# A change to a kernel

A Trainium2 kernel in raw Bass. Each change is traced through the code before it is run; then its result is given, and at the end why.

## The inputs

The reference program's inputs, by name, type and shape:

~~~text
L0_attn_hidden_states: float32 [1, 2048, 512]
L0_attn_q_w: float32 [512, 512]
L0_attn_q_b: float32 [512]
L0_attn_k_w: float32 [512, 512]
L0_attn_k_b: float32 [512]
L0_attn_v_w: float32 [512, 512]
L0_attn_v_b: float32 [512]
L0_attn_o_w: float32 [512, 512]
L0_attn_o_b: float32 [512]
L0_ffn_sw1: float32 [256, 512]
L0_ffn_swg: float32 [256, 512]
L0_ffn_sw2: float32 [512, 256]
L0_ffn_rw1: float32 [16, 256, 128]
L0_ffn_rwg: float32 [16, 256, 128]
L0_ffn_rw2: float32 [16, 128, 256]
L0_ffn_Wg: float32 [16, 512]
L0_ffn_Wdown: float32 [128, 512]
L0_ffn_Wup: float32 [512, 128]
L0_ffn_biases: float32 [16]
L1_attn_w_qkv: float32 [512, 1536]
L1_attn_w_out: float32 [512, 512]
L1_attn_q_gamma: float32 [32]
L1_attn_k_gamma: float32 [32]
L1_ffn_w_router: float32 [512]
L1_ffn_wq: float32 [512, 2048]
L1_ffn_bq: float32 [2048]
L1_ffn_wk: float32 [512, 1024]
L1_ffn_bk: float32 [1024]
L1_ffn_wv: float32 [512, 1024]
L1_ffn_bv: float32 [1024]
L1_ffn_wo: float32 [2048, 512]
L1_ffn_w_gate: float32 [512, 2048]
L1_ffn_w_up: float32 [512, 2048]
L1_ffn_w_down: float32 [2048, 512]
L1_ffn_ln1_w: float32 [512]
L1_ffn_ln2_w: float32 [512]
~~~

## The kernel

This version passes the check below. Parts that the changes do not touch are left out, as marked.

~~~python
from contextlib import ExitStack
import numpy as np
import concourse.bass as bass
from concourse import mybir
P = 128
F32 = mybir.dt.float32
F32R = mybir.dt.float32r
BF16 = mybir.dt.bfloat16
U32 = mybir.dt.uint32
I32 = mybir.dt.int32
ALU = mybir.AluOpType
ACT = mybir.ActivationFunctionType
AX = mybir.AxisListType.X
T = 2048
D = 512
NT = T // P
NC = D // P
TB = 512
NB = T // TB
BT = TB // P
# ... lines 21 to 32 left out
def raw(ap):
    return ap.bitcast(F32)
class Chain:
    def __init__(self, eng, sem):
        self.eng, self.sem, self.n = eng, sem, 0
# ... lines 38 to 41 left out
def mm3(pe, out, parts, start=True, stop=True, **kw):
    last = None
    for n, ((ah, al), (bh, bl)) in enumerate(parts):
        end = n == len(parts) - 1
        pe.matmul(out, ah, bh, start=start and n == 0, stop=False, **kw)
        pe.matmul(out, ah, bl, start=False, stop=False, **kw)
        last = pe.matmul(out, al, bh, start=False, stop=stop and end, **kw)
    return last
def mm32(pe, out, parts, start=True, stop=True, **kw):
    last = None
    for n, (a, b) in enumerate(parts):
        last = pe.matmul(out, a, b, start=start and n == 0, stop=stop and n == len(parts) - 1, **kw)
# ... lines 54 to 57 left out
    def sb(self, name, shape, dt=F32):
        return self.stack.enter_context(self.nc.sbuf_tensor(self.tag + name, shape, dt))
# ... lines 60 to 98 left out
class SplitWeights:
    def __init__(self, G, M, tag, jobs, cols=1024, ring=2, stage=None, first=0, held=0):
# ... lines 101 to 121 left out
    def high(self, act, first=0, end=None):
        for n in range(first, len(self.pieces) if end is None else end):
            hi = self.pieces[n][0]
            if n >= self.held:
                act.wait_ge(self.w_in[n % self.ring], 16 * ((n - self.held) // self.ring + 1))
            act.activation(hi, self.at(n), ACT.Copy).then_inc(self.w_hi, 1)
    def low(self, dve, first=0, end=None):
        for n in range(first, len(self.pieces) if end is None else end):
            hi, lo = self.pieces[n][:2]
            dve.wait_ge(self.w_hi, n + 1)
            dve.tensor_tensor(lo, self.at(n), raw(hi), ALU.subtract).then_inc(self.w_lo, 1)
    def ready(self, pe, job):
        pe.wait_ge(self.w_lo, self.upto[job])
def stage_keys(nc, G, I, S, weights):
    x_in = [G.sem(f"a_x_in{g}") for g in range(NB)]
    var_ready, sd_ready, rstd_ready, xn_ready, xt_ready, hi_ready, lo_ready = (
# ... lines 138 to 144 left out
    G.wt_out = G.sem("kv_wtout")
    RING = 4
# ... lines 147 to 150 left out
    X, xTh, xTl, pss = G.X, G.xTh, G.xTl, G.ps
    with ExitStack() as stack:
        M = Memory(nc, stack, "kv_")
        stats, mv = M.sb("stats", [P, NT, 6]), M.sb("mv", [P, NT, 2])
        ve, sd, rstd, shift = (M.sb(n, [P, NT]) for n in ("ve", "sd", "rstd", "shift"))
        xn = M.sb("xn", [P, RING, D])
# ... lines 157 to 202 left out
            def transposes(t):
                pe.wait_ge(xn_ready, t + 1)
                if t >= 2:
                    pe.wait_ge(lo_ready, t - 1)
                for c in range(NC):
                    last = pe.transpose(pss[XT[t % 2]][:, c * P:(c + 1) * P],
                                        xn[:, t % RING, c * P:(c + 1) * P], G.ident[:, :])
                last.then_inc(xt_ready, 1)
# ... lines 211 to 268 left out
        def _(act):
# ... lines 270 to 279 left out
            def high(t):
                act.wait_ge(xt_ready, t + 1)
                act.activation(xTh[:, :, t * P:(t + 1) * P], turned(t), ACT.Copy).then_inc(hi_ready, 1)
# ... lines 283 to 328 left out
        def _(dve):
# ... lines 330 to 340 left out
            def scales(g):
                cols = slice(g * BT, (g + 1) * BT)
                dve.wait_ge(sd_ready, g + 1)
                chain.done(dve.reciprocal(rstd[:, cols], sd[:, cols]))
                dve.scalar_tensor_tensor(shift[:, cols], mv[:, cols, 0], -1.0, rstd[:, cols], ALU.mult, ALU.mult
                                         ).then_inc(rstd_ready, 1)
            def low(t):
                dve.wait_ge(hi_ready, t + 1)
                cols = slice(t * P, (t + 1) * P)
                dve.tensor_tensor(xTl[:, :, cols], turned(t), raw(xTh[:, :, cols]), ALU.subtract).then_inc(lo_ready, 1)
# ... lines 351 to 415 left out
        G.sum_of = sum_of
def wait(eng, sem, value):
    if not isinstance(value, int) or value > 0:
        eng.wait_ge(sem, value)
# ... lines 420 to 424 left out
def stage_experts(nc, G, I, S):
# ... lines 426 to 428 left out
    t_done, h_done, hh_done, hl_done, down_done = (G.sem("ex_" + n) for n in ("t", "h", "hh", "hl", "down"))
# ... lines 430 to 432 left out
    RING = 4
    LATE = 3
    with ExitStack() as stack:
        M = Memory(nc, stack, "ex_")
# ... lines 437 to 447 left out
        G.acc = acc
# ... lines 449 to 518 left out
        def _(act):
# ... lines 520 to 532 left out
            def high(i, k):
                n = i * 2 * U + k
                act.wait_ge(h_done, n + 1)
                wait(act, down_done, n - RING + 1)
                act.activation(hh[:, k % RING, :], h[:, k % RING, :], ACT.Copy).then_inc(hh_done, 1)
# ... lines 538 to 554 left out
        def _(pool):
            def split(i, e):
                n = i * 2 + e
                pool.wait_ge(w_hi, n + 1)
                pool.tensor_tensor(wl[:, e % 2, :], ws[:, e % 2, :], raw(wh[:, e % 2, :]), ALU.subtract).then_inc(w_lo, 1)
            def low(i, k):
                n = i * 2 * U + k
                pool.wait_ge(hh_done, n + 1)
                wait(pool, down_done, n - RING + 1)
                pool.tensor_tensor(hl[:, k % RING, :], h[:, k % RING, :], raw(hh[:, k % RING, :]), ALU.subtract
                                   ).then_inc(hl_done, 1)
# ... lines 566 to 573 left out
        def _(dve):
# ... lines 575 to 580 left out
            for b in range(NB):
                cols = slice(b * TB, (b + 1) * TB)
                dve.wait_ge(xl_hi, b + 1)
                dve.tensor_tensor(xll[:, cols], acc[b][:, :], raw(xlh[:, cols]), ALU.subtract).then_inc(xl_lo, 1)
            def weigh(i, k):
# ... lines 586 to 591 left out
                dve.scalar_tensor_tensor(rw[:, k % 2, :], gate[k % 2][:, :], 0.0, wb[:, par, b * TB:(b + 1) * TB],
                                         ALU.max, ALU.mult).then_inc(rw_done, 1)
            def hidden(i, k):
# ... lines 595 to 597 left out
                wait(dve, hl_done, n - RING + 1)
                dve.tensor_tensor(h[:, k % RING, :], up[k % 2][:, :], tt[:, k % 2, :], ALU.mult).then_inc(h_done, 1)
# ... lines 600 to 609 left out
def stage_attend0(nc, G, I):
# ... lines 611 to 614 left out
    G.u_mm = G.sem("o0_u_mm")
    acc_hi, acc_lo = G.sem("at_acc_hi"), G.sem("at_acc_lo")
    with ExitStack() as stack:
        M = Memory(nc, stack, "at_")
# ... lines 619 to 645 left out
        def _(pe):
            def queries(b, groups):
                cols = slice(b * TB, (b + 1) * TB)
                for g in groups:
# ... lines 650 to 652 left out
                    mm3(pe, G.ps[4 + n % 2][:, :], [((qh[:, c * D + g * P:c * D + (g + 1) * P], ql[:, c * D + g * P:c * D + (g + 1) * P]),
                                                 (G.xTh[:, c, cols], G.xTl[:, c, cols])) for c in range(NC)]).then_inc(q_mm, 1)
# ... lines 655 to 670 left out
            def attend(b, groups):
                for g in groups:
# ... lines 673 to 683 left out
                    mm3(pe, value_bank(n), [((kvh[:, g, :], kvl[:, g, :]), feature(n))]).then_inc(a_mm, 1)
# ... lines 685 to 712 left out
        def _(act):
            for b in range(NB):
                act.activation(G.acch[:, b * TB:(b + 1) * TB], G.acc[b][:, :], ACT.Copy).then_inc(acc_hi, 1)
# ... lines 716 to 718 left out
            def high(n):
                act.wait_ge(qp_done, n + 1)
                wait(act, a_mm, n - NC + 1)
                act.activation(feature(n)[0], G.X[:, n, :], ACT.Copy).then_inc(qh_done, 1)
# ... lines 723 to 735 left out
            for b in range(NB):
# ... lines 737 to 741 left out
                for g in range(NC):
# ... lines 743 to 747 left out
                    act.activation(zs[:, n % 2, :], G.ps[n % 2][:, :], ACT.Copy).then_inc(zs_sb, 1)
# ... lines 749 to 753 left out
        def _(pool):
            pool.tensor_copy(kvh[:, :, :], G.kvb[:, :, :]).then_inc(kv_hi, 1)
# ... lines 756 to 762 left out
            pool.tensor_tensor(kvl[:, :, :], G.kvb[:, :, :], raw(kvh[:, :, :]), ALU.subtract).then_inc(kv_lo, 1)
            pool.memset(pair32[:, :, :], 0.0).then_inc(pair_done, 1)
            pool.memset(second4[:, :], -1.0).then_inc(second_done, 1)
            pairs = pair32[:, :, :].rearrange("p (a b) (j d) -> p a b j d", b=2, d=HD)
# ... lines 767 to 776 left out
            for n in range(UN):
                pool.wait_ge(qh_done, n + 1)
                hi, lo = feature(n)
                pool.tensor_tensor(lo, G.X[:, n, :], raw(hi), ALU.subtract).then_inc(ql_done, 1)
        @block.vector
        def _(dve):
            chain = Chain(dve, link)
            for b in range(NB):
                cols = slice(b * TB, (b + 1) * TB)
                dve.wait_ge(acc_hi, b + 1)
                dve.tensor_tensor(G.accl[:, cols], G.acc[b][:, :], raw(G.acch[:, cols]), ALU.subtract).then_inc(acc_lo, 1)
# ... lines 788 to 794 left out
            for b in range(NB):
# ... lines 796 to 805 left out
                dve.scalar_tensor_tensor(zz[:, b % 2, :], raw(zh[:, :]), second[:, :], zi[:, :], ALU.mult, ALU.add
# ... lines 807 to 809 left out
                for g in range(NC):
                    n = b * NC + g
                    if b == NB - 1 and 1 <= g <= 2:
                        weights.low(dve, cuts[b] + g - 1, cuts[b] + g)
                    dve.wait_ge(a_mm, n + 1)
                    dve.wait_ge(zs_sb, n + 1)
                    dve.tensor_tensor(G.X[:, n, :], value_bank(n), zs[:, n % 2, :], ALU.mult).then_inc(at_done, 1)
                if b < NB - 1:
                    weights.low(dve, cuts[b], cuts[b + 1])
def stage_output0(nc, G, I, S):
    names = ("r", "t", "h", "hh", "hl", "ath", "atl", "o_mm", "x1")
    r_done, t_done, h_done, hh_done, hl_done, ath_done, atl_done, o_mm, x1_done = (G.sem("o0_" + n) for n in names)
    u_mm = G.u_mm
    x_in = [G.sem(f"o0_x_in{n}") for n in range(2)]
# ... lines 824 to 834 stand in the diff
        jobs = []
        for name, src, cols in (("sw2", "sw2T", 2 * D), ("up", "wupT", D)):
# ... lines 837 to 844 left out
        r = [G.kvb[:, :, :].rearrange("p g n -> p (g n)"), M.sb("r", [P, TB])[:, :]]
        xr = M.sb("xr", [P, 2, D])
# ... lines 847 to 854 stand in the diff
            return w[name][0][:, a:a + n], w[name][1][:, a:a + n]
        def split(b, g):
            cols = slice(b * TB, (b + 1) * TB)
            return G.xTh[:, g, cols], G.xTl[:, g, cols]
# ... lines 859 to 866 stand in the diff
            return [2 * (b + 1) + k] if b + 1 < NB and k < 2 else []
        def pieces_at(b, k):
            return [(QUERIES, QUERIES + 1), (QUERIES + 2,), (QUERIES + 3,), ()][k] if b == NB - 1 else ()
# ... lines 870 to 876 stand in the diff
                sp.dma_start(xr[:, t % 2, :], I["x"][t * P:(t + 1) * P, :]).then_inc(x_in[t % 2], 16)
            def store(t):
                sp.wait_ge(xn_ready, t + 1)
# ... lines 880 to 888 stand in the diff
                sp.dma_start(G.stage[:, n % NC, :], I["w_qkv"][c * P:(c + 1) * P, D:2 * D]).then_inc(k_in, 16)
            load_x(0)
            load_x(1)
            for t in range(NT):
                if t >= 1:
                    store(t - 1)
                if 1 <= t < NT - 1:
# ... lines 896 to 913 stand in the diff
            def biased(t):
                pool.wait_ge(x_in[t % 2], 16 * (t // 2 + 1))
                pool.tensor_tensor(xr[:, t % 2, :], xr[:, t % 2, :], ob[:, :], ALU.add).then_inc(xb_done, 1)
            def residual(t):
                pool.wait_ge(xn_ready, t + 1)
                pool.tensor_tensor(G.X[:, t, :], G.X[:, t, :], xn[:, t % RING, :], ALU.add).then_inc(res_ready, 1)
# ... lines 920 to 928 left out
        def _(pe):
            def shared(b):
                cols = slice(b * TB, (b + 1) * TB)
                for half in range(2):
# ... lines 933 to 941 stand in the diff
                            for c in range(NC)]).then_inc(u_mm, 1)
            def output(t):
# ... lines 944 to 947 left out
                wait(pe, x1_done, t - 1)
                if t == 0:
                    pe.wait_ge(h_done, 1)
                rows = slice(k * P, (k + 1) * P)
# ... lines 952 to 954 left out
                mm3(pe, G.ps[4 + t % 2][:, :], parts).then_inc(o_mm, 1)
            def transposes(t):
                pe.wait_ge(xn_ready, t + 1)
                if t < 2:
                    pe.wait_ge(h_done, 3)
                wait(pe, lo_ready, t - 1)
                for c in range(NC):
# ... lines 962 to 994 stand in the diff
            for b in range(NB):
# ... lines 996 to 998 left out
                    weights.ready(pe, 1)
# ... lines 1000 to 1016 stand in the diff
                act.wait_ge(u_mm, 2 * n + 1)
# ... lines 1018 to 1021 left out
            def highs(n):
                b, half = n // 2, n % 2
                act.wait_ge(h_done, n + 1)
                wait(act, o_mm, (b - 1) * BT)
                act.activation(hsh[:, b % 2, half, :], r[n % 2], ACT.Copy).then_inc(hh_done, 1)
            def attended(b, groups):
                act.wait_ge(u_mm, 4 * (b + 1))
                for g in groups:
                    act.activation(split(b, g)[0], G.X[:, b * NC + g, :], ACT.Copy).then_inc(ath_done, 1)
            def normal(t):
                act.wait_ge(var_ready, t + 1)
# ... lines 1033 to 1038 stand in the diff
                act.activation(xn[:, t % RING, :], G.X[:, t, :], ACT.Identity, bias=shift[:, t % 2:t % 2 + 1],
                               scale=rstd[:, t % 2:t % 2 + 1]).then_inc(xn_ready, 1)
            def high(t):
# ... lines 1042 to 1052 stand in the diff
            highs(0)
            attended(0, (2, 3))
            highs(1)
            rectified(2)
            weights.high(act, 0, QUERIES)
# ... lines 1058 to 1068 stand in the diff
                for n in pieces_at(b, k):
                    act.wait_ge(u_mm, 4 * NB)
# ... lines 1071 to 1078 stand in the diff
            def gated(n):
                dve.wait_ge(t_done, n + 1)
                dve.wait_ge(u_mm, 2 * n + 2)
                dve.tensor_tensor(r[n % 2], G.ps[gate_bank(n) + 1][:, :], r[n % 2], ALU.mult).then_inc(h_done, 1)
            def lows(n):
                b, half = n // 2, n % 2
                dve.wait_ge(hh_done, n + 1)
                dve.tensor_tensor(hsl[:, b % 2, half, :], r[n % 2], raw(hsh[:, b % 2, half, :]), ALU.subtract
                                  ).then_inc(hl_done, 1)
            def attended(b, groups):
                for g in groups:
                    dve.wait_ge(ath_done, b * NC + g + 1)
                    hi, lo = split(b, g)
                    dve.tensor_tensor(lo, G.X[:, b * NC + g, :], raw(hi), ALU.subtract).then_inc(atl_done, 1)
            def total(t):
# ... lines 1094 to 1096 left out
                dve.tensor_tensor(G.X[:, t, :], G.ps[4 + t % 2][:, :], xr[:, t % 2, :], ALU.add).then_inc(x1_done, 1)
            def variance(t):
                dve.wait_ge(x1_done, t + 1)
# ... lines 1100 to 1103 left out
            def scales(t):
                s = slice(t % 2, t % 2 + 1)
                wait(dve, xn_ready, t - 1)
                dve.wait_ge(sd_ready, t + 1)
                chain.done(dve.reciprocal(rstd[:, s], sd[:, :]))
                dve.scalar_tensor_tensor(shift[:, s], mv[:, 0:1], -1.0, rstd[:, s], ALU.mult, ALU.mult
                                         ).then_inc(rstd_ready, 1)
            def low(t):
                dve.wait_ge(hi_ready, t + 1)
# ... lines 1113 to 1122 stand in the diff
            lows(0)
            attended(0, (2, 3))
            lows(1)
# ... lines 1126 to 1148 stand in the diff
                for n in pieces_at(b, k):
# ... lines 1150 to 1163 stand in the diff
        w = {n: (M.sb(n + "h", [P, NC * D], F32R), M.sb(n + "l", [P, NC * D], F32R)) for n in "kv"}
        w["q"] = G.qw[:, 0, :], G.qw[:, 1, :]
# ... lines 1166 to 1169 left out
        sq = M.sb("sq", [P, 2, D])
        ms, sd, rs = (M.sb(n, [P, 2, H0]) for n in ("ms", "sd", "rs"))
# ... lines 1172 to 1177 stand in the diff
        @block.sync
        def _(sp):
            def first_pair(b):
                for k in range(2):
                    sp.wait_ge(qk_out[k], 64 * (2 * b + 2))
                cols = slice(b * TB, (b + 1) * TB)
                for dst, which in ((G.q0, 0), (G.k0, 1)):
                    for n, part in enumerate((0, which, 1 - which)):
                        sp.dma_start(raw(dst[n * HD:(n + 1) * HD, :, cols]),
                                     S.qk[which, part, 0:2 * HD, cols].rearrange("(h d) t -> d h t", h=2)
                                     ).then_inc(first_in, 16)
            weights.load(sp, NC, None)
            for t in range(NT):
                rows = slice(t * P, (t + 1) * P)
                sp.wait_ge(v_sb, t + 1)
                sp.dma_start(S.v[:, :, t, :].rearrange("r p n -> p r n"),
                             vs[:, t % 2, :, :].rearrange("p (r h) n -> p r (h n)", h=2)).then_inc(v_out[t % 2], 16)
                sp.wait_ge(hl_done, 2 * (t + 1))
                for k in range(2):
# ... lines 1197 to 1208 stand in the diff
                cols = slice(t * P, (t + 1) * P)
                return G.xTh[:, c, cols], G.xTl[:, c, cols]
            def product(t, n, bank):
                return mm3(pe, G.ps[bank], [(x(t, c), (w[n][0][:, c * D:(c + 1) * D], w[n][1][:, c * D:(c + 1) * D]))
                                            for c in range(NC)])
            def transposes(t):
# ... lines 1215 to 1220 stand in the diff
            def queries(t):
                if t >= 2:
                    pe.wait_ge(qn_done, 2 * (t - 2) + 1)
                    product(t, "q", 2 * (t % 2)).then_inc(q_mm, 1)
            def keys(t):
                if t >= 2:
                    pe.wait_ge(qn_done, 2 * (t - 2) + 2)
                if t == 0:
                    for c in range(NC):
                        pe.wait_ge(weights.w_lo, c + 1)
                        last = mm3(pe, G.ps[1], [(x(0, c), (w["k"][0][:, c * D:(c + 1) * D], w["k"][1][:, c * D:(c + 1) * D]))],
# ... lines 1232 to 1235 left out
            def values(t):
                if t == 0:
# ... lines 1238 to 1243 stand in the diff
            transposes(0)
            for t in range(2, NT):
# ... lines 1246 to 1252 left out
        def _(act):
            def high(t):
                for k in range(2):
                    act.wait_ge(yt_mm, 2 * t + k + 1)
                    if t >= 2:
                        act.wait_ge(qk_out[t % 2], 64 * (t // 2))
                    act.activation(yh[:, t % 2, k, :, :], G.ps[6 + k].rearrange("p (g n) -> p g n", g=NC),
                                   ACT.Copy).then_inc(hh_done, 1)
            def squares(t, k):
                if k == 1:
                    act.wait_ge(k_mm, t + 1)
                elif t >= 2:
# ... lines 1265 to 1270 left out
            def value(t):
                act.wait_ge(v_mm, t + 1)
                if t >= 2:
# ... lines 1274 to 1279 stand in the diff
            root(0)
            act.wait_ge(ones_done, 1)
            for t in range(1, NT):
# ... lines 1283 to 1287 left out
                high(t - 1)
# ... lines 1289 to 1291 left out
            high(NT - 1)
        @block.gpsimd
        def _(pool):
            for k, n in enumerate(("cos32", "sin32")):
                pool.dma_start(cs[k], I[n].rearrange("(t p) d -> p t d", p=P)).then_inc(tab_in, 16)
            for k, n in enumerate(("q_gamma", "k_gamma")):
                for m in range(2):
                    pool.dma_start(gam[:, k, m, :], I[n][m, :].partition_broadcast(P)).then_inc(tab_in, 16)
            pool.memset(vs[:, :, :, HD:2 * HD], 1.0).then_inc(ones_done, 1)
            pool.wait_ge(tab_in, 96)
            for k in range(2):
                for m in range(2):
                    last = pool.tensor_tensor(tab[:, k, m, :, :], cs[m],
                                              gam[:, k, m, :].unsqueeze(1).to_broadcast([P, NT, HD]), ALU.mult)
            last.then_inc(tables, 1)
            pool.wait_ge(tables, 1)
            for t in range(NT):
                for k in range(2):
                    pool.wait_ge(qn_done, 2 * t + k + 1)
                    wait(pool, y_done, 2 * (t - 1) + k + 1)
                    pool.tensor_tensor(t1[:, k, :].rearrange("p (h d) -> p h d", h=H0),
                                       qn[:, k, :].rearrange("p (h d) -> p h d", h=H0),
                                       tab[:, k, 0, t, :].unsqueeze(1).to_broadcast([P, H0, HD]), ALU.mult).then_inc(t1_done, 1)
            pool.wait_ge(t1_done, 2 * NT)
            pool.memset(raw(G.k0[3 * HD:3 * HD + 2, :, :]), 1.0).then_inc(ones_done, 1)
            pool.wait_ge(ones_done, 2)
        @block.vector
        def _(dve):
            chain = Chain(dve, link)
            weights.low(dve)
            def low(t):
                for k in range(2):
                    dve.wait_ge(hh_done, 2 * t + k + 1)
                    dve.tensor_tensor(yl[:, t % 2, k, :, :], G.ps[6 + k].rearrange("p (g n) -> p g n", g=NC),
                                      raw(yh[:, t % 2, k, :, :]), ALU.subtract).then_inc(hl_done, 1)
            for t in range(NT):
# ... lines 1328 to 1332 left out
                dve.tensor_scalar(ms[:, :, :], ms[:, :, :], 1.0 / HD, RMS_EPS, ALU.mult, ALU.add).then_inc(ms_done, 1)
# ... lines 1334 to 1337 left out
                for k in range(2):
                    dve.tensor_tensor(qn[:, k, :].rearrange("p (h d) -> p h d", h=H0),
                                      G.ps[2 * (t % 2) + k].rearrange("p (h d) -> p h d", h=H0),
                                      rs[:, k, :].unsqueeze(2).to_broadcast([P, H0, HD]), ALU.mult).then_inc(qn_done, 1)
# ... lines 1342 to 1375 left out
def stage_attend1(nc, G, I, S):
# ... lines 1377 to 1391 left out
    first_in, far_ones = G.sem("l1_first_in"), G.sem("l1_far_ones")
# ... lines 1393 to 1399 left out
    with ExitStack() as stack:
        M = Memory(nc, stack, "l1_")
# ... lines 1402 to 1413 left out
        order, before = M.sb("order", [P, SEL]), M.sb("before", [P, P])
# ... lines 1415 to 1425 left out
        def _(sp):
            def load(pair, par, early):
# ... lines 1428 to 1430 left out
                for dst, which, sem in ((q, 0, q_in[par]), (k, 1, k_in[par])):
                    for n, part in enumerate((0, which, 1 - which)):
                        sp.dma_start(raw(dst[par][n * HD:(n + 1) * HD, :, :]),
                                     S.qk[which, part, rows, :].rearrange("(h d) t -> d h t", h=2)).then_inc(sem, 16)
                load_values(pair, par)
            def load_values(pair, par):
                sp.dma_start(v[par][:, :, :, :].rearrange("p t h n -> p (t h n)"),
                             S.v[bass.ds(pair, 1), :, :, :].rearrange("a p t n -> (a p) (t n)")).then_inc(v_in[par], 16)
# ... lines 1439 to 1449 left out
            for dst, which in ((q, 0), (k, 1)):
                for n, part in enumerate((0, which, 1 - which)):
                    sp.dma_start(raw(dst[0][n * HD:(n + 1) * HD, :, cols]),
                                 S.qk[which, part, 0:2 * HD, cols].rearrange("(h d) t -> d h t", h=2)
                                 ).then_inc(first_in, 16)
            load(1, 1, True)
            sp.dma_start(sr[:, :], S.score.partition_broadcast(P)).then_inc(sr_in, 16)
            load_routed_qkv(sp, G, I)
            def body(i, first, last):
                for u in range(2 * NB):
                    par, b, _, _, no = unit(i, u)
                    if last and u == NB + 1:
                        sp.wait_ge(o_out[0], 64 * (PAIRS * NB // 2 - 1))
                        sp.wait_ge(av_mm, (PAIRS - 1) * KEYS)
                        sp.dma_start(G.out_o[:, :, :], S.o[:, 0:TB].rearrange("(g p) t -> p g t", p=P)).then_inc(out_o_in, 16)
                    if last and u == NB + 2:
                        sp.wait_ge(o_out[1], 64 * (PAIRS * NB // 2 - 1))
                        sp.dma_start(dn[:, :], sums_of(S.den, 0, 2)).then_inc(den_in, 16)
                    if last and u == NB + 3:
                        sp.wait_ge(rden, 1)
                        sp.dma_start(sums_of(S.rden, 0, 2), dn[:, :]).then_inc(rden_out, 16)
                        sp.wait_ge(rden_out, 16)
                        for n in range(2):
                            sp.dma_start(z[:, n, :], S.rden[n, :, :]).then_inc(z_in, 16)
# ... lines 1474 to 1532 left out
        def _(pe):
            def maximum(i, n):
# ... lines 1535 to 1540 left out
                if kind == "chunk":
                    _, _, _, m, c, k0, k1 = sequence[n]
                    if h == 0 and m == 0 and c == 0:
                        if par == 0 and isinstance(i, int) and i == 0:
                            if b == NB - 1:
                                pe.wait_ge(first_in, 96)
# ... lines 1547 to 1559 left out
            def scores(i, u, j):
                par, b, keys, _, no = unit(i, u)
                kt, qa, qz = plans[b].keys[j]
                n = keys + j
                wait(pe, p_done, n - 1)
                if j == 0:
                    pe.wait_ge(mr_sb, 2 * no + 2)
                    if isinstance(i, int) and i == 0 and u == NB:
                        pe.wait_ge(far_ones, 1)
                width = (qz - qa + 1) * P
                slot = step_slot(b, j)
                for h in range(2):
                    bank = G.ps[2 * slot + h]
                    last = pe.matmul(bank[:, 0:width], k[par][0:KM, h, kt * P:(kt + 1) * P],
                                     q[par][0:KM, h, qa * P:(qz + 1) * P], start=True, stop=True)
                last.then_inc(s_mm, 1)
# ... lines 1576 to 1717 left out
        def _(dve):
# ... lines 1719 to 1756 left out
            def ranks(t):
# ... lines 1758 to 1766 left out
                else:
                    dve.tensor_scalar(junk[:, t % 2, 0:t * P], sr[:, 0:t * P], own, 0.0, ALU.is_ge, ALU.add,
                                      accum_out=count[:, t, 0:1])
                dve.tensor_scalar(junk[:, t % 2, t * P:T], sr[:, t * P:T], own, 0.0, ALU.is_gt, ALU.add,
                                  accum_out=count[:, t, 1:2])
# ... lines 1772 to 1821 left out
        self.xs, self.sc = M.sb("xs", [P, NS, D]), M.sb("sc", [P, NS])
# ... lines 1823 to 1859 left out
def stage_output1(nc, G, I, S, R, out):
# ... lines 1861 to 1866 left out
    with ExitStack() as stack:
        M = Memory(nc, stack, "o1_")
# ... lines 1869 to 1928 left out
        def _(dve):
# ... lines 1930 to 1935 left out
            def low(b, g):
                dve.wait_ge(ohi, b * NC + g + 1)
                dve.tensor_tensor(ol[:, b % 2, g, :], o[b % 2][:, g, :], raw(oh[:, b % 2, g, :]), ALU.subtract).then_inc(olo, 1)
# ... lines 1939 to 2000 left out
def stage_routed(nc, G, I, R, out):
# ... lines 2002 to 2005 left out
    s_mm, nm_done, p_done, pn_done, pt_mm, pt_done, av_mm, o_done, wo_mm, x1_done, gu_mm, sig_done, m_done, dn_mm, delta_done, gate_done = (
# ... lines 2007 to 2013 left out
    with ExitStack() as stack:
        M = Memory(nc, stack, "ro_")
# ... lines 2016 to 2025 left out
        xs, cs, sc, hn, hT = R.xs, R.cs, R.sc, R.hn, R.hT
# ... lines 2027 to 2065 left out
        def _(pe):
            pe.wait_ge(hT_done, NS)
            def transposes(n):
                pe.wait_ge(y_done, n + 1)
                wait(pe, yt_done, n - 1)
                for j in range(HB):
                    last = pe.transpose(G.ps[2 + n % 2][:, j * P:(j + 1) * P], y[:, n % 2, j * P:(j + 1) * P], G.ident[:, :])
                last.then_inc(yt_mm, 1)
# ... lines 2074 to 2090 left out
            def scores(h):
                wait(pe, p_done, NS * (h - 2))
                bank = G.ps[SB[h % 3]]
                for m in range(NS):
                    out = bank[:, m * P:(2 * m + 1) * P]
                    pe.matmul(out, qT[:, h, m * P:(m + 1) * P], kT[:, h * NHK // NHQ, 0:(m + 1) * P],
                              start=m == 0, stop=False, skip_group_check=True)
                    last = pe.matmul(bank[:, 2 * m * P:(2 * m + 1) * P], G.identb[:, :], G.lower[:, :],
                                     start=False, stop=True, skip_group_check=True)
                last.then_inc(s_mm, 1)
# ... lines 2101 to 2146 left out
        def _(act):
            def rotated(n):
                w, off, u, m, dst = units[n]
                act.wait_ge(yt_mm, n + 1)
                act.activation(dst[:, u * HB:(u + 1) * HB, m * P:(m + 1) * P],
                               G.ps[2 + n % 2].rearrange("p (h n) -> p h n", h=HB), ACT.Copy).then_inc(yt_done, 1)
            for n in range(len(units)):
                rotated(n)
            def probabilities(h):
                for m in range(NS):
# ... lines 2157 to 2159 left out
                    act.activation(pr[:, h % 3, m * P:(2 * m + 1) * P], G.ps[SB[h % 3]][:, m * P:(2 * m + 1) * P], ACT.Exp,
                                   bias=nm[:, h % 3, m:m + 1], scale=scale,
                                   accum_out=ssum[:, h % 3, m:m + 1]).then_inc(p_done, 1)
            def spread(h):
                act.wait_ge(pt_mm, h + 1)
                wait(act, av_mm, h - 1)
                act.activation(pt[:, h % 2, :], G.ps[2 + h % 2][:, 0:3 * P], ACT.Copy).then_inc(pt_done, 1)
            def output(h):
                act.wait_ge(av_mm, h + 1)
                act.activation(oT[:, h, :], G.ps[4 + h % 2][:, 0:SEL], ACT.Copy).then_inc(o_done, 1)
# ... lines 2170 to 2179 left out
            act.activation(gate[:, :], sc[:, :], ACT.Sigmoid).then_inc(gate_done, 1)
# ... lines 2181 to 2185 left out
        def _(dve):
# ... lines 2187 to 2212 left out
            def maxima(h):
# ... lines 2214 to 2220 left out
                dve.tensor_scalar(nm[:, h % 3, :], nm[:, h % 3, :], scale, None, ALU.mult).then_inc(nm_done, NS)
# ... lines 2222 to 2234 left out
            for m in range(NS):
                dve.wait_ge(wo_mm, m + 1)
                dve.tensor_tensor(x1[:, m, :], G.ps[m], xs[:, m, :], ALU.add).then_inc(x1_done, 1)
            dve.wait_ge(x1_done, NS)
            R.normalise(dve, chain, x1[:, :, :], 1)
            R.weigh(dve, G, 1)
            for f in range(NF):
                dve.wait_ge(sig_done, f + 1)
                chain.done(dve.tensor_tensor(sig[:, f % 2, :], G.ps[2 + f % 2][:, 0:SEL], sig[:, f % 2, :], ALU.mult))
                dve.tensor_tensor(qT[:, f, :], G.ps[2 + f % 2][:, SEL:2 * SEL], sig[:, f % 2, :], ALU.mult).then_inc(m_done, 1)
            dve.wait_ge(gate_done, 1)
            dve.tensor_tensor(x1[:, :, :], x1[:, :, :], xs[:, :, :], ALU.subtract).then_inc(x1_done, 1)
            dve.wait_ge(x1_done, NS + 1)
            for m in range(NS):
                dve.wait_ge(dn_mm, m + 1)
                chain.done(dve.tensor_tensor(hn[:, m, :], G.ps[4 + m], x1[:, m, :], ALU.add))
                dve.tensor_scalar(hn[:, m, :], hn[:, m, :], gate[:, m:m + 1], None, ALU.mult).then_inc(delta_done, 1)
# ... lines 2252 to 2256 left out
        self.xn = dram("layer1_xn", [T, D])
# ... lines 2258 to 2262 left out
        self.score = dram("layer1_scores", [T])
# ... lines 2264 to 2267 left out
        M = Memory(nc, stack)
        self.banks = stack.enter_context(nc.psum_tensor("banks", [P, 8, BANK], F32))
        self.ps = [self.banks[:, i, :] for i in range(8)]
        self.ident, self.identb = M.sb("ident", [P, P]), M.sb("identb", [P, P], BF16)
# ... lines 2272 to 2275 left out
        self.kvb, self.ksb = M.sb("kvb", [P, NC, P]), M.sb("ksb", [P, NC, P // HD])
        self.score = M.sb("score", [P, NT])
# ... lines 2278 to 2280 left out
    def sem(self, name):
        self.sems.append(self.nc.alloc_semaphore(name=name))
        return self.sems[-1]
# ... lines 2284 to 2287 left out
def program(nc, I, out):
    S = Scratch(nc)
    with ExitStack() as stack:
        G = Globals(nc, stack)
        stage_constants(nc, G)
        with ExitStack() as features:
            M = Memory(nc, features)
            G.xTh, G.xTl = M.sb("xTh", [P, NC, T], F32R), M.sb("xTl", [P, NC, T], F32R)
# ... lines 2296 to 2327 left out
            stage_qkv(nc, G, I, S)
        G.give_back_semaphores()
        with ExitStack() as routed:
# ... lines 2331 to 2338 left out
            stage_attend1(nc, G, I, S)
            R = Routed(G, Memory(nc, routed))
            stage_output1(nc, G, I, S, R, out)
# ... lines 2342 to 2345 left out
def rotary(width):
    inv = np.float32(1.0) / np.float32(10000.0) ** (np.arange(0, width, 2, dtype=np.float32) / np.float32(width))
    ang = np.arange(T, dtype=np.float32)[:, None] * inv[None, :].astype(np.float32)
# ... lines 2349 to 2353 left out
LAYOUT = {
    "x": lambda a: a["L0_attn_hidden_states"][0],
    "qT": lambda a: a["L0_attn_q_w"].T,
    "kT": lambda a: a["L0_attn_k_w"].T,
    "vT": lambda a: a["L0_attn_v_w"].T,
    "oT": lambda a: a["L0_attn_o_w"].T,
    "q_b": lambda a: a["L0_attn_q_b"].reshape(NC, P).T,
# ... lines 2361 to 2363 left out
    "wgT": lambda a: a["L0_ffn_Wg"].T,
    "biases": lambda a: a["L0_ffn_biases"],
    "wdT": lambda a: a["L0_ffn_Wdown"].T,
    "wupT": lambda a: a["L0_ffn_Wup"].T,
    "sw1T": lambda a: a["L0_ffn_sw1"].T,
    "swgT": lambda a: a["L0_ffn_swg"].T,
    "sw2T": lambda a: a["L0_ffn_sw2"].T,
    "w_qkv": lambda a: a["L1_attn_w_qkv"],
# ... lines 2372 to 2378 stand in the diff
       for n in ("wq", "bq", "wk", "bk", "wv", "bv", "wo", "w_gate", "w_up", "w_down")},
    "ew": lambda a: np.concatenate([a["L0_ffn_rw1"].transpose(0, 2, 1), a["L0_ffn_rwg"].transpose(0, 2, 1),
# ... lines 2381 to 2383 left out
def kernel(**inputs):
# ... lines 2385 to 2391 left out
    out = nc.dram_tensor("out", [T, D], F32, kind="ExternalOutput").ap()
# ... lines 2393 to 2395 left out
    return res.results[0]["out"].reshape(1, T, D)
~~~

## The check

Each version is built for the chip and then run in the instruction-level simulator with its race detector on. The run must end, and the outputs must be finite and agree with the reference within bounds. A version can fail by a data race, a semaphore race, a deadlock, NaN or inf, wrong values, a read of memory that it has not written, or a refusal by the build. The simulator fills memory that was never written with NaN and refuses most reads of bytes that still belong to an earlier tile.

## Change 1, to the kernel above

~~~diff
--- before.py
+++ after.py
@@ -824,11 +824,9 @@
     xb_done, b_in, q_mm, k_in = (G.sem("o0_" + n) for n in ("xb", "b_in", "q_mm", "k_in"))
     var_ready, sd_ready, rstd_ready, xn_ready, xt_ready, hi_ready, lo_ready, res_ready, link = (
         G.sem("b_" + n) for n in ("var", "sd", "rstd", "xn", "xt", "hi", "lo", "res", "link"))
-    wr_in, wrh_done, wr_done, sc_mm, row_sb, pair_mm, pair_sb, r_stored = (G.sem("b_" + n) for n in (
-        "wr_in", "wrh", "wr", "sc_mm", "row_sb", "pair_mm", "pair_sb", "r_stored"))
-    RING = 3
+    wr_in, sc_done, r_stored = (G.sem("b_" + n) for n in ("wr_in", "sc", "r_stored"))
+    RING = 4
     xn_stored = [G.sem(f"b_xn_stored{n}") for n in range(RING)]
-    row_stored = [G.sem(f"b_row_stored{n}") for n in range(2)]
     with ExitStack() as stack:
         M = Memory(nc, stack, "o0_")
         w = dict(G.sw, o=(G.wqh, G.wql))
@@ -847,8 +845,7 @@
         stats, mv = M.sb("stats", [P, 6]), M.sb("mv", [P, 2])
         ve, sd = M.sb("ve", [P, 1]), M.sb("sd", [P, 1])
         rstd, shift = M.sb("rstd", [P, 2]), M.sb("shift", [P, 2])
-        xn, row = M.sb("xn", [P, RING, D]), M.sb("row", [2, 2, TB])
-        wr, wrh, wrl = M.sb("wr", [P, NC]), M.sb("wrh", [P, NC, 2], F32R), M.sb("wrl", [P, NC, 2], F32R)
+        xn, wr, weighed = M.sb("xn", [P, RING, D]), M.sb("wr", [P, D]), M.sb("weighed", [P, D], BF16)
         block = stack.enter_context(nc.Block())
         def cut(name, width, c, col, n):
             a = c * width + col
@@ -859,8 +856,6 @@
         def gate_bank(n):
             return {0: 4, 1: 2, 2: 6, 3: 0}.get(n, 0 if n % 2 else 2)
         before_bank = {4: 1, 5: 3, 6: 4, 7: 5}
-        def score_banks(b):
-            return (G.ps[2], G.ps[3]) if b < NB - 1 else (G.ps[4], G.ps[5])
         def halves_at(b, k):
             if b == 0:
                 return [3] if k == 0 else []
@@ -870,7 +865,7 @@
         @block.sync
         def _(sp):
             weights.load(sp, 0, NC)
-            sp.dma_start(wr[:, :], I["w_router"]).then_inc(wr_in, 16)
+            sp.dma_start(wr[:, :], I["w_router"].partition_broadcast(P)).then_inc(wr_in, 16)
             sp.dma_start(ob[:, :], I["o_b"].partition_broadcast(P)).then_inc(b_in, 16)
             def load_x(t):
                 wait(sp, x1_done, t - 1)
@@ -880,9 +875,6 @@
                 sp.dma_start(S.xn[t * P:(t + 1) * P, :], xn[:, t % RING, :]).then_inc(xn_stored[t % RING], 16)
                 sp.wait_ge(res_ready, t + 1)
                 sp.dma_start(S.r[t * P:(t + 1) * P, :], G.X[:, t, :]).then_inc(r_stored, 16)
-            def store_scores(b):
-                sp.wait_ge(row_sb, b + 1)
-                sp.dma_start(S.score[b * TB:(b + 1) * TB].unsqueeze(0), row[0:1, b % 2, :]).then_inc(row_stored[b % 2], 16)
             def key_weights(c):
                 n = PIECES + c
                 sp.wait_ge(weights.w_lo, n - NC + 1)
@@ -896,18 +888,13 @@
                     load_x(t + 1)
                 if t == 1:
                     weights.load(sp, NC, None)
-                if t % BT == BT - 1 and t > BT:
-                    store_scores(t // BT - 1)
             for c in range(NC):
                 key_weights(c)
             store(NT - 1)
-            store_scores(NB - 1)
             sp.wait_ge(k_in, 16 * NC)
             sp.wait_ge(r_stored, NT * 16)
             for n in range(RING):
                 sp.wait_ge(xn_stored[n], 16 * len(range(n, NT, RING)))
-            for n in range(2):
-                sp.wait_ge(row_stored[n], 16 * NB // 2)
         @block.gpsimd
         def _(pool):
             pool.wait_ge(b_in, 16)
@@ -933,9 +920,6 @@
                     n = 2 * b + half
                     if n in before_bank:
                         pe.wait_ge(h_done, before_bank[n] + 1)
-                    if n == 6:
-                        pe.wait_ge(row_sb, 1)
-                        pe.wait_ge(pair_sb, 1)
                     for k, name in enumerate(("swg", "sw1")):
                         mm3(pe, G.ps[gate_bank(n) + k][:, :], [
                             (cut(name, HID, c, half * P, P), (G.xTh[:, c, cols], G.xTl[:, c, cols]))
@@ -962,33 +946,11 @@
                     last = pe.transpose(G.ps[6 + t % 2][:, c * P:(c + 1) * P], xn[:, t % RING, c * P:(c + 1) * P],
                                         G.ident[:, :])
                 last.then_inc(xt_ready, 1)
-            def scores(b):
-                if b == 0:
-                    pe.wait_ge(wr_done, 1)
-                pe.wait_ge(lo_ready, (b + 1) * BT)
-                if b < NB - 2:
-                    pe.wait_ge(h_done, 2 * (b + 2) + 1)
-                elif b == NB - 2:
-                    pe.wait_ge(row_sb, NB - 2)
-                    pe.wait_ge(pair_sb, NB - 2)
-                else:
-                    pe.wait_ge(x1_done, NT)
-                cols = slice(b * TB, (b + 1) * TB)
-                mm3(pe, score_banks(b)[0][0:2, :], [((wrh[:, c, :], wrl[:, c, :]), (G.xTh[:, c, cols], G.xTl[:, c, cols]))
-                                                    for c in range(NC)]).then_inc(sc_mm, 1)
-            def pairs(b):
-                pe.wait_ge(row_sb, b + 1)
-                for k in range(BT):
-                    last = pe.transpose(score_banks(b)[1][:, 2 * k:2 * k + 2], row[:, b % 2, k * P:(k + 1) * P],
-                                        G.ident[0:2, 0:2])
-                last.then_inc(pair_mm, 1)
             def queries(t):
                 pe.wait_ge(lo_ready, t + 1)
                 weights.ready(pe, 2)
                 if t == 0:
                     pe.wait_ge(h_done, 2 * NB)
-                else:
-                    pe.wait_ge(row_sb, NB - 1)
                 mm3(pe, G.ps[2 * t], [((G.xTh[:, c, t * P:(t + 1) * P], G.xTl[:, c, t * P:(t + 1) * P]),
                                        (G.qw[:, 0, c * D:(c + 1) * D], G.qw[:, 1, c * D:(c + 1) * D]))
                                       for c in range(NC)]).then_inc(q_mm, 1)
@@ -1000,17 +962,12 @@
                 for k in range(BT):
                     t = b * BT + k
                     output(t)
-                    if t >= 1:
-                        transposes(t - 1)
-                    if b >= 1 and k == 1:
-                        scores(b - 1)
-                    if b >= 1 and k == 2:
-                        pairs(b - 1)
+                    if t >= 2:
+                        transposes(t - 2)
+            transposes(NT - 2)
             queries(0)
             transposes(NT - 1)
             queries(1)
-            scores(NB - 1)
-            pairs(NB - 1)
         @block.scalar
         def _(act):
             def rectified(n):
@@ -1033,6 +990,7 @@
                 act.activation(sd[:, :], ve[:, :], ACT.Sqrt).then_inc(sd_ready, 1)
                 wait(act, xt_ready, t - RING + 1)
                 wait(act, res_ready, t - RING + 1)
+                wait(act, sc_done, t - RING + 1)
                 if t >= RING:
                     act.wait_ge(xn_stored[t % RING], 16 * (t // RING))
                 act.wait_ge(rstd_ready, t + 1)
@@ -1042,11 +1000,6 @@
                 act.wait_ge(xt_ready, t + 1)
                 act.activation(G.xTh[:, :, t * P:(t + 1) * P], G.ps[6 + t % 2].rearrange("p (c n) -> p c n", c=NC),
                                ACT.Copy).then_inc(hi_ready, 1)
-            def score_row(b):
-                act.wait_ge(sc_mm, b + 1)
-                if b >= 2:
-                    act.wait_ge(row_stored[b % 2], 16 * (b // 2))
-                act.activation(row[:, b % 2, :], score_banks(b)[0][0:2, :], ACT.Copy).then_inc(row_sb, 1)
             rectified(0)
             rectified(1)
             attended(0, (0, 1))
@@ -1058,11 +1011,9 @@
             highs(2)
             for t in range(NT):
                 b, k = t // BT, t % BT
-                if t >= 1:
-                    high(t - 1)
+                if t >= 2:
+                    high(t - 2)
                 normal(t)
-                if b >= 1 and k == 1:
-                    score_row(b - 1)
                 for n in halves_at(b, k):
                     rectified(n)
                     highs(n)
@@ -1071,8 +1022,8 @@
                     weights.high(act, n, n + 1)
                 if b + 1 < NB and k in (1, 2):
                     attended(b + 1, (2 * k - 2, 2 * k - 1))
+            high(NT - 2)
             high(NT - 1)
-            score_row(NB - 1)
         @block.vector
         def _(dve):
             chain = Chain(dve, link)
@@ -1113,10 +1064,13 @@
                 cols = slice(t * P, (t + 1) * P)
                 dve.tensor_tensor(G.xTl[:, :, cols], G.ps[6 + t % 2].rearrange("p (c n) -> p c n", c=NC),
                                   raw(G.xTh[:, :, cols]), ALU.subtract).then_inc(lo_ready, 1)
-            def score_columns(b):
-                dve.wait_ge(pair_mm, b + 1)
-                dve.tensor_copy(G.score[:, b * BT:(b + 1) * BT], score_banks(b)[1][:, 0:2 * BT].rearrange(
-                    "p (t n) -> p t n", n=2)[:, :, 0]).then_inc(pair_sb, 1)
+            def score(t):
+                if t == 0:
+                    dve.wait_ge(wr_in, 16)
+                dve.wait_ge(xn_ready, t + 1)
+                wait(dve, sc_done, t)
+                dve.scalar_tensor_tensor(weighed[:, :], xn[:, t % RING, :], 1.0, wr[:, :], ALU.mult, ALU.mult,
+                                         accum_out=G.score[:, t:t + 1]).then_inc(sc_done, 1)
             gated(0)
             gated(1)
             attended(0, (0, 1))
@@ -1126,23 +1080,16 @@
             gated(2)
             weights.low(dve, 0, QUERIES)
             lows(2)
-            dve.wait_ge(wr_in, 16)
-            for n in range(2):
-                last = dve.tensor_copy(wrh[:, :, n:n + 1], wr[:, :].unsqueeze(2))
-            last.then_inc(wrh_done, 1)
-            dve.wait_ge(wrh_done, 1)
-            for n in range(2):
-                last = dve.tensor_tensor(wrl[:, :, n:n + 1], wr[:, :].unsqueeze(2), raw(wrh[:, :, n:n + 1]), ALU.subtract)
-            last.then_inc(wr_done, 1)
+            dve.memset(G.score[:, :], 0.0)
             for t in range(NT):
                 b, k = t // BT, t % BT
-                if b >= 1 and k == 3:
-                    score_columns(b - 1)
                 total(t)
                 variance(t)
+                if t >= 2:
+                    low(t - 2)
+                scales(t)
                 if t >= 1:
-                    low(t - 1)
-                scales(t)
+                    score(t - 1)
                 for n in halves_at(b, k):
                     gated(n)
                     lows(n)
@@ -1150,14 +1097,16 @@
                     weights.low(dve, n, n + 1)
                 if b + 1 < NB and k in (1, 2):
                     attended(b + 1, (2 * k - 2, 2 * k - 1))
+            low(NT - 2)
             low(NT - 1)
-            score_columns(NB - 1)
-            dve.wait_ge(pair_sb, NB)
+            score(NT - 1)
+            dve.wait_ge(sc_done, NT)
 def stage_qkv(nc, G, I, S):
     names = ("q_mm", "k_mm", "v_mm", "sq", "ms", "sd", "qn", "t1", "t2", "y", "yt_mm", "hh", "hl", "v_sb", "link", "tables", "ones")
     q_mm, k_mm, v_mm, sq_done, ms_done, sd_done, qn_done, t1_done, t2_done, y_done, yt_mm, hh_done, hl_done, v_sb, link, tables, ones_done = (
         G.sem("qkv_" + n) for n in names)
-    tab_in, first_in = G.sem("qkv_tab_in"), G.sem("qkv_first_in")
+    tab_in, first_in, score_mm, score_sb, score_out = (
+        G.sem("qkv_" + n) for n in ("tab_in", "first_in", "score_mm", "score_sb", "score_out"))
     qk_out, v_out = ([G.sem(f"qkv_{n}{k}") for k in range(2)] for n in ("qk_out", "v_out"))
     with ExitStack() as stack:
         M = Memory(nc, stack, "qkv_")
@@ -1172,6 +1121,7 @@
         qn, t1, t2 = (M.sb(n, [P, 2, D]) for n in ("qn", "t1", "t2"))
         yh, yl = M.sb("yh", [P, 2, 2, NC, P], F32R), M.sb("yl", [P, 2, 2, NC, P], F32R)
         vs = M.sb("vs", [P, 2, H0, 2 * HD])
+        scores = G.kvb[0:NT, 0, :]
         gam = t2[:, 0, 0:4 * HD].rearrange("p (k m d) -> p k m d", k=2, m=2)
         cs = [t1[:, m, :].rearrange("p (t d) -> p t d", d=HD) for m in range(2)]
         block = stack.enter_context(nc.Block())
@@ -1197,12 +1147,16 @@
                     for part, y in enumerate((yh, yl)):
                         sp.dma_start(S.qk[k, part, :, rows].rearrange("(g p) t -> p g t", p=P),
                                      raw(y[:, t % 2, k, :, :])).then_inc(qk_out[t % 2], 16)
+                if t == BT:
+                    sp.wait_ge(score_sb, 1)
+                    sp.dma_start(S.score.rearrange("(t p) -> t p", p=P), scores).then_inc(score_out, 16)
                 if t % BT == 1 and t > BT:
                     first_pair(t // BT - 1)
             for k in range(2):
                 sp.wait_ge(v_out[k], 16 * NT // 2)
                 sp.wait_ge(qk_out[k], 64 * NT // 2)
             sp.wait_ge(first_in, 96 * (NB - 1))
+            sp.wait_ge(score_out, 16)
         @block.tensor
         def _(pe):
             def x(t, c):
@@ -1215,6 +1169,8 @@
                 for k in range(2):
                     pe.wait_ge(y_done, 2 * t + k + 1)
                     wait(pe, hl_done, 2 * (t - 1) + k + 1)
+                    if t == 0 and k == 1:
+                        pe.wait_ge(score_sb, 1)
                     for g in range(NC):
                         last = pe.transpose(G.ps[6 + k][:, g * P:(g + 1) * P], t2[:, k, g * P:(g + 1) * P], G.ident[:, :])
                     last.then_inc(yt_mm, 1)
@@ -1238,6 +1194,7 @@
                     weights.ready(pe, 1)
                 wait(pe, v_sb, t - 1)
                 product(t, "v", 4 + t % 2).then_inc(v_mm, 1)
+            pe.transpose(G.ps[7][0:NT, 0:P], G.score[:, :], G.ident[:, :]).then_inc(score_mm, 1)
             keys(0)
             keys(1)
             values(0)
@@ -1274,6 +1231,8 @@
                     act.wait_ge(v_out[t % 2], 16 * (t // 2))
                 act.activation(vs[:, t % 2, :, 0:HD], G.ps[4 + t % 2].rearrange("p (h d) -> p h d", h=H0),
                                ACT.Copy).then_inc(v_sb, 1)
+            act.wait_ge(score_mm, 1)
+            act.activation(scores, G.ps[7][0:NT, 0:P], ACT.Copy).then_inc(score_sb, 1)
             weights.high(act)
             squares(0, 0)
             squares(0, 1)
@@ -2372,7 +2331,7 @@
     "w_out": lambda a: a["L1_attn_w_out"],
     "q_gamma": lambda a: halves(a["L1_attn_q_gamma"]),
     "k_gamma": lambda a: halves(a["L1_attn_k_gamma"]),
-    "w_router": lambda a: a["L1_ffn_w_router"].reshape(NC, P).T,
+    "w_router": lambda a: a["L1_ffn_w_router"].reshape(D),
     "ln1_w": lambda a: a["L1_ffn_ln1_w"].reshape(NC, P).T,
     "ln2_w": lambda a: a["L1_ffn_ln2_w"].reshape(NC, P).T,
     **{n: (lambda a, n=n: a["L1_ffn_" + n])
~~~

### Trace

1. Hunks in order.
- 824: `wrh_done`, `wr_done`, `sc_mm`, `row_sb`, `pair_mm`, `pair_sb` and `row_stored` go. `sc_done` comes, and RING goes from 3 to 4.
- 847: `xn` gets 4 slots, `wr` becomes [P, D] F32, `weighed` is [P, D] BF16, and `row`, `wrh`, `wrl` go.
- 859: `score_banks` goes.
- 870 to 896: SP broadcasts `w_router`; the score stores and their final waits go.
- 933, 962, 1000: PE loses `scores`, `pairs` and three waits outside them; `transposes` lags by 2.
- 1033 to 1071: ACT's `normal` waits `sc_done`; `high` lags by 2; `score_row` goes.
- 1113 to 1150: DVE gets `score(t)` and a memset of `G.score`; `low` lags by 2.
- qkv: three semaphores, `scores = G.kvb[0:NT, 0, :]`, a PE transpose through bank 7, an ACT copy, a DMA to `S.score`.
- 2372: `w_router` becomes flat [D].

2. Space. Before: `xn` 3·2048 = 6144, `row` 2·512·4 = 4096, `wr` 16, `wrh` and `wrl` 32 each, in all 10320 bytes a partition. After: 8192 + 2048 + 1024 = 11264. Growth is 944 bytes; the total cannot be formed from the printed lines. Semaphores: output0 loses six names and two `row_stored`, and gains one name and one `xn_stored`, so 6 fewer; qkv has 3 more. The count falls.

3. Does the ring of 4 cover every reader of `xn`? `normal(4)` writes slot 0, last written by t=0. It waits `xt_ready` 1, `res_ready` 1, `sc_done` 1 and `xn_stored[0]` 16·(4//4)=16. The PE, Pool, DVE and DMA readers of t=0 are each named. At t=15 (slot 3, previous t=11) the counts are 12, 12, 12 and 48: twelve instructions are 0..11, and slot 3 was stored at 3, 7, 11. SP's last waits are 16·4 = 64 per slot. The readers are closed by those four waits.

4. Could the lag of 2 make a cycle? Take t=4. DVE `total(4)` needs `output(4)`. `output(4)` waits `x1_done` 3, given by `total(2)`. `variance(4)` follows, then `low(2)`, which needs `hi_ready` 3. ACT `high(2)` comes before `normal(4)` and needs `xt_ready` 3. PE `transposes(2)` stands after `output(4)` and needs `xn_ready` 3 (`normal(2)`) and `lo_ready` 1 (`low(0)`, DVE trip 2). Then `scales(4)` gives `rstd_ready` 5 to `normal(4)`. `score(3)` waits `xn_ready` 4, from the ACT trip before. No wait points forward.

5. First trips: at t=0 there is no `high` or `low`. `score(0)` runs in DVE trip 1 and waits `wr_in` 16 and `xn_ready` 1. PE `transposes(0)` runs at t=2 and waits `h_done` 3, from `gated(2)`, which precedes the DVE loop. Last trips: DVE trip 15 does `low(13)`, `scales(15)`, `score(14)` and its query pieces. PE then does `transposes(14)`, needing `xn_ready` 15 and `lo_ready` 13. `queries(0)` waits for weight pieces that DVE splits inside its loop, ahead of `low(14)`. `transposes(15)` needs `lo_ready` 14, which `low(13)` gives. `high(14)`, `high(15)`, `low(14)`, `low(15)` and `score(15)` follow. All finish.

6. Does the late `high(t)` overwrite `xTh` still needed? Its columns t held the attended values read by `output(t)`. `xt_ready` t+1 comes from a transpose issued after `output(t)` on PE, and the Trainium skill's "TensorE: Matmul & The Clock Gate" states that matmuls start and complete in program order. `attended(b+1)` writes other columns.

7. Waits that left with the removed blocks. Half n=6 waited `row_sb` and `pair_sb` because `scores(0)` used banks 2 and 3. Now its banks 2, 3 were last held by n=4, and `before_bank[6]` gives `h_done` 5. n=7 in banks 0, 1 waits `h_done` 6, after n=5. `queries(1)` writes bank 2, last held by n=6; `queries(0)` ahead of it waits `h_done` 8. The `x1_done` NT wait protected banks 4 and 5 from `scores(3)`, which no longer exists. Banks 6, 7: `transposes(t)` waits `lo_ready` t-1, meaning `low(t-2)` has read its bank. Each wait lost its consumer. The calls of `shared` are in left out lines; `halves_at` fixes halves 4, 5 in b=1 and 6, 7 in b=2.

8. Small tiles on the lagged path. `rstd` and `shift` slot t%2 is rewritten by `scales(t)` after `xn_ready` t-1, so `normal(t-2)` has read it. `mv` is read in `scales(t)` before `variance(t+1)` on the same engine, an order the diff keeps.

9. `score(t)` operands: `xn` and `wr` are both [128, 512] F32 in SBUF from partition 0, scalar 1.0, output BF16 in SBUF, accumulator in an F32 column. `weighed` is overwritten each trip, after `wait(dve, sc_done, t)`. Is the memset of `G.score`, which increments nothing, ordered before `score(0)`? Between them stands `chain.done(dve.reciprocal(...))` in `scales`, and "PSUM — Partial Sum Buffer" in the Trainium skill gives VectorE a strict FIFO queue, so the memset is behind that completed operation.

10. Is the sum right? The products are fp32 inside the engine, and `accum_out` is F32, so a bf16 `weighed` need not round it. The printed `ranks` passes `ALU.add` as its second operation beside `accum_out`, while the new call passes mult. Whether the accumulator of this three-operand form always adds, the Trainium skill does not say. Zeroed columns suit both an overwriting sum and one that adds to what is there. This stays a risk, not a fault on the printed lines.

11. Score row in qkv: in [128, 16], identity [128, 128], out `G.ps[7][0:NT, 0:P]` = [16, 128] F32, inside one bank. DVE ended output0 on `dve.wait_ge(sc_done, NT)`, so all 16 columns exist. ACT waits `score_mm` 1, copies to `G.kvb[0:16, 0, :]` and increments `score_sb`. The next writer of bank 7 is `transposes(0)` with k=1, which waits `score_sb` 1; products use banks 0 to 5. ACT's new wait comes before `weights.high(act)`, but PE's transpose is ahead of `keys(0)` and waits for nothing in this stage.

12. Store: row t, column p goes to `S.score[t*P+p]`, the token that `G.score[p, t]` holds. SP waits `score_sb` 1 at t=4 and `score_out` 16 at the end. `kvb` was `r[0]` in output0; its last readers there, `highs(6)` and `lows(6)`, finished in that block. No printed qkv line uses `kvb` otherwise. `ranks` compares `sr` with the column itself, so the PE pass must be exact; the old code also had one of the two forms go through an fp32 transpose.

13. `w_router` flat [512] with `partition_broadcast(P)` has the form used for `o_b`, and gives [128, 512], matching `wr`. Element d multiplies `xn` column d; the old form paired c·P+p with the same feature.

14. Weighing: no unordered access, cycle, bank clash or stale slot appears. The riskiest new access is bank 7, shared by the score transpose and `transposes(0)`, and `pe.wait_ge(score_sb, 1)` closes it. The remaining doubt is the meaning of `accum_out` with a second operation of mult and a bf16 output, which would show as wrong values or a refusal. The forecast is a pass.

Verdict before the run: it passes the check (chance of passing: 76 in 100).

### Result

The version passed the check. It also gave the right result on a Trainium2 chip.

## Why change 1 passed

A near version failed with a data race:

~~~text
RaceCondition: Single-core race (core 0)
WRITE(o0_weighed) without proper synchronization with prior op WRITE(o0_weighed) which is DVE instruction #669, but this WRITE is only synchronized with DVE instructions through #668.
[cut]
~~~

From that version to this one:

~~~diff
--- before.py
+++ after.py
@@ -1069,4 +1069,5 @@
                     dve.wait_ge(wr_in, 16)
                 dve.wait_ge(xn_ready, t + 1)
+                wait(dve, sc_done, t)
                 dve.scalar_tensor_tensor(weighed[:, :], xn[:, t % RING, :], 1.0, wr[:, :], ALU.mult, ALU.mult,
                                          accum_out=G.score[:, t:t + 1]).then_inc(sc_done, 1)
~~~

The easiest place to break is the scratch tile `weighed`. It has one slot, and every `score(t)` writes it whole, on DVE. In the loop, `score(t - 1)` is followed by the next trip's `chain.done(dve.reciprocal(...))` before the next score, so those pairs have a completion between them, as far as the printed calls show.

The tail differs. In trip 15 `score(14)` comes after `scales(15)`; then come `low(14)`, `low(15)` and `score(15)`. The wait `xn_ready` 16 leads back through `normal(15)` to `rstd_ready` 16, which `scales(15)` gave before `score(14)`. `transposes(15)` needs only `lo_ready` 14, and `normal(15)` needs only `sc_done` 12. None of these covers `score(14)`.

The near version lacked only `wait(dve, sc_done, t)`. Its message has a WRITE of `o0_weighed` synchronized through #668 while the prior WRITE is #669. That fits the end of `scales(15)` and then `score(14)`, so the pair is likely `score(14)` and `score(15)`. The added line makes `score(15)` wait for `sc_done` 15.

The rule comes from the message: two writes of the same bytes of one tile on DVE need a wait that covers the first, or an explicit drain, between them; issue order is not enough. What the near version does on a chip is not run; no printed line reads `weighed`.

The trace in hindsight. The forecast was right. Step 9 decided it: it quotes `wait(dve, sc_done, t)` as the line between overwrites of `weighed`. It did not find that the tail pair, `score(14)` and `score(15)`, is where the line is needed. Step 5 is false in one detail: it gives DVE trip 15 query pieces, but `pieces_at(3, 3)` is `()`, and the last piece is split in trip 14; its conclusion is unaffected. The recount gives 10320 and 11264 bytes, growth 944, 6 fewer semaphores in output0, and `sc_done` 12 with `xn_stored` 48 at t=15. The result settles step 10's doubt: `accum_out` with a second `ALU.mult` and a BF16 output builds and gives scores that pass, in the simulator and on the chip. Step 10 was a guess until then. The space total, `chain.done` and the calls of `shared` rested on left-out lines.

To carry over. When a per-trip DVE instruction writes a one-slot scratch tile that nobody reads, check that each write waits for the completion of the one before, and trace the calls after the loop separately, since the chained waits that separate writes inside the loop may be missing there.
